# A change to a kernel

A Trainium2 kernel in raw Bass. Each change is traced through the code before it is run; then its result is given, and at the end why.

## The inputs

From the reference program:

~~~python
kernel_name = 'mk_macaron_d1_jaxref_r8_55cd96'
~~~

The reference program's inputs, by name, type and shape:

~~~text
L0_attn_x: float32 [8, 512, 128]
L0_attn_w_qkv: float32 [3072, 128]
L0_attn_w_fproj: float32 [64, 32]
L0_attn_b_fproj: float32 [64]
L0_attn_w_out: float32 [128, 1024]
L0_attn_b_out: float32 [128]
L0_ffn_gate_w: float32 [8, 128]
L0_ffn_we_gate: float32 [8, 128, 128]
L0_ffn_we_up: float32 [8, 128, 128]
L0_ffn_we_down: float32 [8, 128, 128]
L0_ffn_ws_gate: float32 [256, 128]
L0_ffn_ws_up: float32 [256, 128]
L0_ffn_ws_down: float32 [128, 256]
~~~

## The kernel

This version passes the check below. Parts that the changes do not touch are left out, as marked.

~~~python
from contextlib import ExitStack
import concourse.bass as bass
from concourse import mybir
F32 = mybir.dt.float32
F32R = mybir.dt.float32r
BF16 = mybir.dt.bfloat16
I32 = mybir.dt.int32
ALU = mybir.AluOpType
ACT = mybir.ActivationFunctionType
AX = mybir.AxisListType
P = 128
B, T, D = 8, 512, 128
TT = T // P
HEADS, DH = 16, 64
INNER = HEADS * DH
PAIRS = HEADS // 2
# ... lines 17 to 19 left out
CAPACITY = -(-5 * B * T * TOPK // (4 * E))
# ... lines 21 to 30 left out
CHUNKS = B // CB
# ... lines 32 to 48 left out
def ffn_units():
    shared, routed = range(NSH), range(NSH, GROUPS)
    first = [(b, g) for gs in (shared, routed) for b in range(CB) for g in gs]
    return first + [(b, g) for b in range(CB, B) for g in range(GROUPS)]
# ... lines 53 to 67 left out
def macaron(nc, x, w_gate_up, w_down, gate_t, w_qk, w_v, w_out, b_out, fproj, bproj,
            rope, fourier, consts, consts_b, codes, rows, out):
    with ExitStack() as ctx:
# ... lines 71 to 74 left out
        x_tok = sb("x_tok", [P, B, TT, D])
# ... lines 76 to 80 left out
        qk_hi = sb("qk_hi", [P, PAIRS, QK, P], F32R)
        qk_lo = sb("qk_lo", [P, PAIRS, QK, P], F32R)
        v_hi = sb("v_hi", [P, INNER], F32R)
        v_lo = sb("v_lo", [P, INNER], F32R)
        wo = sb("wo", [P, PAIRS, D])
# ... lines 86 to 108 left out
        st_qk = work[:, 0:PAIRS * QK * P].rearrange("p (a b n) -> p a b n", a=PAIRS, b=QK)
# ... lines 110 to 120 left out
        comb_w = sb("comb_w", [P, B * TT, E])
# ... lines 122 to 129 left out
        shifted, exps, probs, others, equal = (routing(n) for n in range(5))
        chosen = route_room[:, 5 * CT * E:7 * CT * E].rearrange("p (w t e) -> p w t e", w=TOPK, e=E)
        neg_max = sb("neg_max", [P, 2, P])
        own_rows = sb("own_rows", [P, TT])
        shift = sb("shift", [P, 2, T], F32R)
# ... lines 135 to 140 left out
        den_d = nc.dram_tensor("den_d", (B * PAIRS, 4, T // 2), F32).ap()
        rec_d = nc.dram_tensor("rec_d", (B * PAIRS, 2, T), F32).ap()
# ... lines 143 to 150 left out
        banks = ctx.enter_context(nc.psum_tensor("banks", [P, 8, T], F32))
        bank = [banks[:, i, :] for i in range(8)]
# ... lines 153 to 160 left out
        def setup_sync(sp):
# ... lines 162 to 172 left out
            for b in range(CB, B):
# ... lines 174 to 177 left out
            sp.dma_start(own_rows[:], rows).then_inc(in_att, 16)
        def attention_weights(sp):
            sp.dma_start(work[:, 0:PAIRS * QK * P], w_qk).then_inc(in_att, 16)
            sp.dma_start(st_v, w_v).then_inc(in_att, 16)
        def setup_act(act):
            act.wait_ge(in_first, 32)
            act.wait_ge(consts_ready, 5)
            for n in range(2 * CB):
                first = n // 2 * 2 * E
                ins = nc.scalar.activation(gate_hl[:, n, first:first + E], gate_w[:], ACT.Copy)
# ... lines 188 to 195 left out
        def gate_up_high(act, n):
            act.wait_ge(in_ffn, 16)
            nc.scalar.activation(gate_up_part(gu_hi[:].rearrange("p g n -> p (g n)"), n), gate_up_part(st_gu, n),
                                 ACT.Copy).then_inc(w_hi_ready, 1)
# ... lines 200 to 264 left out
        def ffn(tag, last, share_d, follow=None):
            s = {n: sem(f"{tag}_{n}") for n in (
                "normed", "xn_ready", "xn_first", "xt_ps", "x_hi_ready", "x_lo_ready", "logits_t", "logits_copied", "logits", "shifted", "exps", "masks", "pos",
# ... lines 268 to 271 left out
            XT, LP = bank[6], bank[7]
# ... lines 273 to 291 left out
            def at_least(eng, sem_, n):
                if n > 0:
                    eng.wait_ge(sem_, n)
# ... lines 295 to 303 left out
            def turned_at(i):
                return next((b for b in range(B) if DOWN_AT[last_of(b)] + 1 == i), None)
            def hid(i):
                return hid_first[i % len(hid_first)] if i < WINDOW else hid_later[i % len(hid_later)]
            def used_by(i):
                return max((n for n in range(i) if hid(n) is hid(i)), default=-1)
# ... lines 310 to 322 left out
            def pe(pe, ahead=None):
                def front(b):
                    if last and b == CB:
                        pe.wait_ge(att["den_copied"], att["ys"])
# ... lines 327 to 330 left out
                    if b >= CB:
                        pe.wait_ge(s["x_lo_ready"], b)
# ... lines 333 to 336 left out
                def logits_t(c):
                    pe.wait_ge(s["x_lo_ready"], CB * (c + 1))
# ... lines 339 to 366 left out
                def gate_up(i):
                    b, g = UNITS[i]
                    pe.wait_ge(s["x_lo_ready"], b + 1)
# ... lines 370 to 388 left out
                def transpose_y(b):
                    pe.wait_ge(s["y_copied"], b + 1)
                    pe.wait_ge(s["x_lo_ready"], fronts_before(b))
                    pe.wait_ge(s["logits_copied"], logits_before(b))
                    at_least(pe, s["x_done"], b)
                    if last and b == 0:
                        pe.wait_ge(att["y_done"], att["ys"])
# ... lines 396 to 400 left out
                def period(i):
# ... lines 402 to 404 left out
                    if turned_at(i) is not None:
                        transpose_y(turned_at(i))
                    if batch_at(i, FRONT_AT) is not None:
# ... lines 408 to 452 left out
            def fronts_before(b):
                return CB + sum(1 for i in range(DOWN_AT[last_of(b)] + 1) if batch_at(i, FRONT_AT) is not None)
            def logits_before(b):
                return 1 + sum(1 for i in range(DOWN_AT[last_of(b)] + 1) if chunk(i)[0] < CHUNKS and chunk(i)[1] == LOGITS_AT)
            def turns_before(b):
                at = next((i for i in range(N) if batch_at(i, FRONT_AT) == b), -1)
                return sum(1 for i in range(at + 1) if turned_at(i) is not None)
            def act(act, ahead=None):
                def tokens(b):
                    c = b // CB
                    if last and b == 0:
                        act.wait_ge(att["xt_ps"], B)
                    act.wait_ge(s["normed"], c + 1)
                    at_least(act, s["xt_ps"], b - 1)
                    for t in range(TT):
                        n = b % CB * TT + t
                        ins = nc.scalar.activation(xn2[b % CB][:, t, :], x_tok[:, b, t, :], ACT.Identity,
                                                   scale=rs_c[:, n:n + 1], bias=shift_c[:, n:n + 1])
                    ins.then_inc(s["xn_ready"], 1)
                def odd_tokens():
                    act.wait_ge(s["normed"], 1)
                    for t in range(TT):
                        n = TT + t
                        ins = nc.scalar.activation(xn2[1][:, t, :], x_tok[:, 1, t, :], ACT.Identity,
                                                   scale=rs_c[:, n:n + 1], bias=shift_c[:, n:n + 1])
                    ins.then_inc(s["xn_first"], 1)
                def x_high(b):
                    act.wait_ge(s["xt_ps"], b + 1)
                    nc.scalar.activation(xh(b), front_ps(b)[:], ACT.Copy).then_inc(s["x_hi_ready"], 1)
                def copy_logits(c):
                    act.wait_ge(s["logits_t"], c + 1)
                    at_least(act, s["logits"], c)
                    nc.scalar.activation(log_t[0:GATE_ROWS], logits_bank(c)[0:GATE_ROWS], ACT.Copy).then_inc(s["logits_copied"], 1)
# ... lines 486 to 488 left out
                def copy_shares(c):
# ... lines 490 to 492 left out
                    nc.scalar.activation(comb_rows, rows_ps(c), ACT.Copy).then_inc(s["rows_ready"], 1)
# ... lines 494 to 497 left out
                def copy_y(b):
                    act.wait_ge(s["down"], last_of(b) + 1)
                    at_least(act, s["yt_ps"], b)
                    nc.scalar.activation(y_f, Y[b % 2][:], ACT.Copy, scale=0.5).then_inc(s["y_copied"], 1)
                def period(i):
# ... lines 503 to 507 left out
                    if batch_at(i, FRONT_AT) is not None:
                        x_high(batch_at(i, FRONT_AT))
                    if batch_at(i, TOKENS_AT) is not None:
# ... lines 511 to 521 left out
                    if turned_at(i + 1) is not None:
# ... lines 523 to 548 left out
            def dve(dve, ahead=None):
# ... lines 550 to 565 left out
                def route(n, c):
# ... lines 567 to 586 left out
                    elif n == 6:
                        routed.mark(tt(probs, exps, per_e(rest), ALU.mult))
                    elif n in (7, 13):
                        routed.mark(reduce(best[:, n // 13], probs if n == 7 else others, AX.X, ALU.max))
                    elif n in (8, 14):
                        routed.mark(tt(equal, probs if n == 8 else others, per_e(best[:, n // 14]), ALU.is_equal))
# ... lines 593 to 598 left out
                    elif n == 12:
                        routed.mark(stt(others, chosen[:, 0], -4.0, probs, ALU.mult, ALU.add))
# ... lines 601 to 603 left out
                    elif n == 19:
                        dve.wait_ge(s["masks"], c + 1)
                        routed.mark(tt(others, probs, mask_b[:], ALU.mult))
# ... lines 607 to 619 left out
                def x_low(b):
                    dve.wait_ge(s["x_hi_ready"], b + 1)
                    tt(xl(b), front_ps(b)[:], xh(b), ALU.subtract).then_inc(s["x_lo_ready"], 1)
# ... lines 623 to 633 left out
                def residual(b):
                    dve.wait_ge(s["yt_ps"], b + 1)
                    xb = x_tok[:, b].rearrange("p t d -> p (t d)")
                    tt(xb, XT[:], xb, ALU.add).then_inc(s["x_done"], 1)
                def period(i):
# ... lines 639 to 643 left out
                    if turned_at(i) is not None:
                        residual(turned_at(i))
                    for n in first_route.get(i, ()):
                        route(n, 0)
                    if batch_at(i, FRONT_AT) is not None:
# ... lines 649 to 672 left out
                elif ahead == "low":
# ... lines 674 to 680 left out
                if not last:
# ... lines 682 to 688 left out
                    dve.wait_ge(in_x, 16 * (B - CB))
# ... lines 690 to 708 left out
            def sync(sp):
# ... lines 710 to 720 left out
                        of = share_d[c, b % CB, :, HALF_E * h:HALF_E * (h + 1), :].unsqueeze(0)
                        sp.dma_start(share[b % 2][:, h], of.broadcast_to([P, TT, HALF_E, P]))\
                          .then_inc(in_share[b % 2][h], 16)
                def store(b):
                    sp.wait_ge(s["x_done"], b + 1)
                    sp.dma_start(out[b].rearrange("(t p) d -> p t d", p=P), x_tok[:, b]).then_inc(stored, 16)
                for c in range(CHUNKS):
                    share_out(c)
                    if last and c == 0:
                        sp.wait_ge(att["den_ps"], att["ys"])
                        att["sync"](sp, True)
                    for b in range(CB * c, CB * (c + 1)):
                        share_in(b)
                        if last and b >= 3:
                            store(b - 3)
                    if not last and c == 1:
                        sp.wait_ge(s["down"], WINDOW)
                        attention_weights(sp)
                if last:
                    for b in range(B - 3, B):
                        store(b)
                    sp.wait_ge(stored, 16 * B)
            return dict(tensor=pe, scalar=act, vector=dve, gpsimd=pool, sync=sync, x_done=s["x_done"], s=s, units=N)
        def attention():
            s = {n: sem(f"att_{n}") for n in (
                "xn_ready", "xt_ps", "x_hi_ready", "x_lo_ready", "k_ps", "qk_ps", "roped",
                "turned", "with_fourier", "k_sum", "q_sum", "k_high", "q_high", "low", "v_ps", "v_ready",
                "max_ps", "maxes", "shift_ps", "shift_ready", "scores", "probs", "o_ps", "o_copied",
                "den_ps", "den_copied", "den_out", "den_in", "rec_ready", "rec_out", "o_ready",
                "y_ps", "y_done", "bias_added", "early_roped", "norms", "last_applied", "late_sum", "early_sum", "early_norm")}
            rec_in = (sem("att_rec_in0"), sem("att_rec_in1"))
            SA, SB, M2 = (banks[:, i:i + 2, :] for i in (0, 2, 4))
            S = (SB, SA, SB, SA)
            O, W, OW = bank[6], bank[7], banks[:, 6:8, :]
            M = (M2, OW, M2, OW)
            KQ, MT, XT = SA, SB[:, 0, 0:P], SB[:, 1, :]
            OWN = (slice(0, DH), slice(DH, P))
            Q, K = 0, 1
            N = B * PAIRS
            HALF = T // 2
            W_ALL = 3 + PAIRS + 2
            PERIODS = range(0, N)
            QK_FROM, V_FROM = -40, -14
            EARLY_NORM_AT = {-15: range(0, 4), -14: range(4, 7), -13: range(7, 10), -12: range(10, 13), -11: range(13, 16)}
            EARLY_FRONT_AT = -9
            EARLY_PART_AT = {-8: (0, K), -7: (0, Q), -5: (1, K), -4: (1, Q), 9: (2, K), 10: (2, Q)}
            EARLY_MAXIMA_AT, EARLY_TURN_AT, EARLY_VALUES_AT = (4, 5, 6, 7), 8, (11, 12, 13)
            EARLY_HIGH_AT = {-1: (0, K), 1: (0, Q), 9: (1, K), 10: (1, Q)}
            STATS_AT = {-6: range(0, 5), -3: range(5, 10), -2: range(10, 15), -1: range(15, 20)}
            SMALL_AT = {0: (1, 2), 1: (3, 4), 2: (5, 6), 11: range(7, 11), 12: range(11, LN_STAGES)}
            END_STATS_AT = {5: range(0, 4), 6: range(4, 8)}
            END_AT = {p: (n,) for n, p in enumerate([p for p in range(7, 28) if p % PAIRS != 4], 1) if n < LN_STAGES}
            def at_least(eng, sem_, n):
                if n > 0:
                    eng.wait_ge(sem_, n)
            ORDER = (2, 3, 0, 1)
            def own_bank(g):
# ... lines 778 to 783 stand in the diff
                return 0 <= g < N
            def value_tile(p):
                n = p + 3
                return (n // (2 * TT), n // TT % 2, n % TT) if 0 <= n < B * 2 * TT else None
            def front_at(p):
                return (p + 4) // PAIRS if (p + 4) % PAIRS == 0 and 1 <= (p + 4) // PAIRS < B else None
            def qk_high(act, b):
                act.wait_ge(in_att, 16 * 6)
                pair = bass.ds(b, 1)
                nc.scalar.activation(qk_hi[:, pair], st_qk[:, pair], ACT.Copy).then_inc(w_hi_ready, 1)
            def qk_low(dve, b):
                dve.wait_ge(w_hi_ready, b + 4)
                pair = bass.ds(b, 1)
                nc.vector.tensor_tensor(qk_lo[:, pair], st_qk[:, pair], qk_hi[:, pair],
                                        ALU.subtract).then_inc(w_lo_ready, 1)
            def sets(g):
                return (g + 1) % SETS
            def early_pe(pe, k):
                if k == EARLY_FRONT_AT:
                    pe.wait_ge(s["early_norm"], 1)
                    pe.wait_ge(ffn1["s"]["rows_ready"], CHUNKS)
                    front(0, W)
                if k in EARLY_PART_AT:
                    g, part = EARLY_PART_AT[k]
                    pe.wait_ge(w_lo_ready, 4 + g)
                    pe.wait_ge(s["x_lo_ready"], 1)
                    if part == K:
                        at_least(pe, s["roped"], g)
                        at_least(pe, s["shift_ready"], g - 1)
                    else:
                        pe.wait_ge(s["early_roped"], g + 1)
                    project(g, part, W).then_inc(s["k_ps" if part == K else "qk_ps"], 1)
                if k in EARLY_MAXIMA_AT:
                    qt = EARLY_MAXIMA_AT.index(k)
                    if qt == 0:
                        pe.wait_ge(s["k_high"], 1)
                        pe.wait_ge(s["q_high"], 1)
                        pe.wait_ge(s["roped"], 2)
                        pe.wait_ge(ffn1["x_done"], B - 1)
                    at_least(pe, s["maxes"], qt)
                    maxima_products(0, qt, banks[:, 6:8, :])
                if k == EARLY_TURN_AT:
                    pe.wait_ge(s["maxes"], TT)
                    nc.tensor.transpose(W[:, 0:P], neg_max[:, 0, :], ident[:]).then_inc(s["shift_ps"], 1)
                if k in EARLY_VALUES_AT:
                    n = EARLY_VALUES_AT.index(k)
                    if n == 0:
                        pe.wait_ge(w_lo_ready, W_ALL)
                        pe.wait_ge(s["roped"], 3)
                    at_least(pe, s["v_ready"], n)
                    value_products(n - len(EARLY_VALUES_AT))
            first_norm = sem("att_first_norm")
            norm_count = Steps(None, first_norm)
            def early_norm(dve, n):
                norm_count.eng = dve
                last = norm_stage(norm_count, n, lambda t: x_tok[:, 0, t, :])
                if last is not None:
                    last.then_inc(s["early_norm"], 1)
            def early_act(act, k):
                if k >= QK_FROM and (k - QK_FROM) % 4 == 0 and (k - QK_FROM) // 4 < PAIRS:
                    qk_high(act, (k - QK_FROM) // 4)
                if k - V_FROM in (0, 1):
                    cols = slice((k - V_FROM) * T, (k - V_FROM + 1) * T)
                    nc.scalar.activation(v_hi[:, cols], st_v[:, cols], ACT.Copy).then_inc(w_hi_ready, 1)
                if k == EARLY_FRONT_AT:
                    act.wait_ge(s["xt_ps"], 1)
                    nc.scalar.activation(x2_hi[:, 0], W, ACT.Copy).then_inc(s["x_hi_ready"], 1)
# ... lines 851 to 855 left out
            def high(act, g, part):
                act.wait_ge(s["k_sum" if part == K else "q_sum"], g + 1)
                nc.scalar.activation(qk_h[:, sets(g), part], turn[:, g % 2, part], ACT.Copy)\
                  .then_inc(s["k_high" if part == K else "q_high"], 1)
            def copy_values(act, p):
                b, half, t = value_tile(p)
                act.wait_ge(s["v_ps"], p + 4)
                at_least(act, s["o_ps"], (b - 1) * PAIRS + (half + 1) * TT)
                nc.scalar.activation(v_all[:, t, half * T:(half + 1) * T], W, ACT.Copy).then_inc(s["v_ready"], 1)
            def maxima_products(g, qt, to):
                for h in range(2):
                    ins = nc.tensor.matmul(to[:, h, :], qk_h[OWN[h], sets(g), Q, qt * P:(qt + 1) * P],
                                           qk_h[OWN[h], sets(g), K, :], start=True, stop=True)
                ins.then_inc(s["max_ps"], 1)
            def value_products(p):
                b, half, t = value_tile(p)
# ... lines 872 to 875 left out
            def maxima_of(g, qt, of):
                return nc.vector.tensor_reduce(neg_max[:, g % 2, qt::DH], of, AX.X, ALU.max, negate=True)
            def spread(g, of):
                return nc.vector.tensor_tensor(shift[:, g % 2, :].rearrange("p (t q) -> p t q", t=TT),
                                               of.unsqueeze(1).broadcast_to([P, TT, P]),
                                               own_rows[:].unsqueeze(2).broadcast_to([P, TT, P]), ALU.mult)
# ... lines 882 to 885 left out
                if n < LN_STAGES - 1:
                    norm_small(steps, n, size)
                else:
                    steps.wait()
                    nc.vector.scalar_tensor_tensor(shift_of[:], mean_of[:], -1.0, rs_of[:], ALU.mult,
                                                   ALU.mult).then_inc(s["norms"], 1)
            def early_dve(dve, k):
                steps.eng = dve
                if k >= QK_FROM and (k - QK_FROM) % 4 == 0 and (k - QK_FROM) // 4 < PAIRS:
                    qk_low(dve, (k - QK_FROM) // 4)
                if k - V_FROM in (0, 1):
                    cols = slice((k - V_FROM) * T, (k - V_FROM + 1) * T)
                    dve.wait_ge(w_hi_ready, 4 + PAIRS + k - V_FROM)
                    nc.vector.tensor_tensor(v_lo[:, cols], st_v[:, cols], v_hi[:, cols],
                                            ALU.subtract).then_inc(w_lo_ready, 1)
                for n in EARLY_NORM_AT.get(k, ()):
                    if n == 0:
                        dve.wait_ge(ffn1["x_done"], 1)
                    early_norm(dve, n)
                if k == EARLY_FRONT_AT:
                    x_low(dve, 0, W)
                if k in EARLY_PART_AT:
                    g, part = EARLY_PART_AT[k]
                    dve.wait_ge(s["k_ps" if part == K else "qk_ps"], g + 1)
                    at_least(dve, s["turned"], 64 * g)
                    at_least(dve, s["low"], g - 1)
                    nc.vector.tensor_tensor(turn[:, g % 2, part], W, rope_t[:, 0, :], ALU.mult)
                    nc.vector.tensor_tensor(side[:, part], W, rope_t[:, 1, :], ALU.mult)\
                      .then_inc(s["early_roped" if part == K else "roped"], 1)
                if k in EARLY_MAXIMA_AT:
                    qt = EARLY_MAXIMA_AT.index(k)
                    dve.wait_ge(s["max_ps"], qt + 1)
                    maxima_of(0, qt, banks[:, 6:8, :]).then_inc(s["maxes"], 1)
                if k == EARLY_TURN_AT:
                    dve.wait_ge(s["shift_ps"], 1)
                    spread(0, W[:, 0:P]).then_inc(s["shift_ready"], 1)
                for n in STATS_AT.get(k, ()):
                    if n % TT == 0:
                        dve.wait_ge(ffn1["x_done"], 2 + n // TT)
                    statistics(dve, n, stats_all, 1)
                for n in SMALL_AT.get(k, ()):
                    small_step(n, LATER, mean_all, rs_all, shift_all)
            def early_pool(pool_, k):
                pool(pool_, k)
            def front(b, to):
                for t in range(TT):
                    ins = nc.tensor.transpose(to[:, t * P:(t + 1) * P], xn[:, t, :], ident[:])
                ins.then_inc(s["xt_ps"], 1)
            def project(g, part, to):
                x = g // PAIRS % 2
                for n, (w, a) in enumerate(((qk_hi, x2_hi), (qk_lo, x2_hi), (qk_hi, x2_lo))):
                    ins = nc.tensor.matmul(to, w[:, g % PAIRS, part, :], a[:, x], start=(n == 0), stop=(n == 2))
                return ins
            def x_low(dve, b, of):
                dve.wait_ge(s["x_hi_ready"], b + 1)
                nc.vector.tensor_tensor(x2_lo[:, b % 2], of, x2_hi[:, b % 2],
# ... lines 942 to 997 stand in the diff
                                               start=False, stop=True)
# ... lines 999 to 1012 stand in the diff
                                               pt[:, g % 2, kt, h * T:(h + 1) * T], start=(kt == ORDER[0]), stop=(kt == ORDER[-1]))
                    if kt == ORDER[1]:
                        ins.then_inc(s["last_applied"], 1)
                    if kt == ORDER[-1]:
                        ins.then_inc(s["o_ps"], 1)
                def denominators(g, p):
# ... lines 1019 to 1026 stand in the diff
                            for a in range(2):
                                c, first = 32 * (2 * h + a), h * T + a * HALF
                                ins = nc.tensor.matmul(den_bank(g)[c:c + 32, 0:HALF], ones_f[:],
                                                       pt[:, g % 2, kt, first:first + HALF], start=(kt == 2), stop=(kt == 3))
# ... lines 1031 to 1038 stand in the diff
                    ins.then_inc(s["y_ps"], 1)
                def period(p):
                    new, nxt, last = p + 3, p + 1, p - 1
                    if exists(nxt):
                        maxima(nxt, 0)
                    if exists(last):
                        scores(last, 2)
                    if exists(nxt):
                        maxima(nxt, 1)
                    if exists(last):
                        scores(last, 3)
                    else:
                        scores(p, 0)
                    if exists(nxt):
                        maxima(nxt, 2)
                    if exists(last):
                        scores(p, 0)
                    else:
                        scores(p, 1)
                    if exists(nxt):
                        maxima(nxt, 3)
                    if exists(last):
                        scores(p, 1)
                    if exists(last):
                        for kt in ORDER:
# ... lines 1064 to 1069 stand in the diff
                        ffn2["tensor"](pe, "logits")
                    if front_at(p) is not None:
                        pe.wait_ge(s["xn_ready"], front_at(p))
                        at_least(pe, s["probs"], p * TT + 1)
# ... lines 1074 to 1081 stand in the diff
                        pe.wait_ge(s["o_copied"], p)
                        pe.wait_ge(s["den_copied"], p - 1)
                        ffn2["tensor"](pe, "fronts")
                if tail is None:
                    pe.wait_ge(ffn1["x_done"], B)
                    for p in PERIODS:
                        period(p)
                    scores(N - 1, 2)
                    scores(N - 1, 3)
                    denominators(N - 2, N - 1)
                    ffn2["tensor"](pe, "turn")
                    for kt in ORDER:
                        apply_v(N - 1, kt)
                elif tail == 0:
                    project_out(N - 4, N)
                elif tail == 1:
                    denominators(N - 1, N)
                elif tail == 3:
                    project_out(N - 3, N)
                elif tail == 5:
                    project_out(N - 2, N)
                elif tail == 10:
                    project_out(N - 1, N)
            def act(act, tail=None):
                def x_high(b):
                    act.wait_ge(s["xt_ps"], b + 1)
                    nc.scalar.activation(x2_hi[:, b % 2], XT, ACT.Copy).then_inc(s["x_hi_ready"], 1)
                def exponentials(g, kt):
                    act.wait_ge(s["scores"], g * TT + kt + 1)
                    if kt == 0:
                        at_least(act, s["early_sum"], g - 1)
                    if kt == 2:
                        at_least(act, s["den_ps"], g - 1)
                    nc.scalar.activation(pt[:, g % 2, kt, :], S[kt].rearrange("p h q -> p (h q)"),
                                         ACT.Exp, scale=QSCALE).then_inc(s["probs"], 1)
                def normalise_tokens(b):
                    late = b - 1 - LATER // TT
                    act.wait_ge(s["norms"], 1 + (late >= 0))
                    act.wait_ge(s["xt_ps"], b)
                    rs_of, shift_of = (rs_end, shift_end) if late >= 0 else (rs_all, shift_all)
                    for t in range(TT):
                        n = (late if late >= 0 else b - 1) * TT + t
# ... lines 1124 to 1129 stand in the diff
                    nc.scalar.activation(o_raw[:, g % 3], o_bank(g), ACT.Copy).then_inc(s["o_copied"], 1)
                def copy_den(g):
                    act.wait_ge(s["den_ps"], g + 1)
                    at_least(act, s["den_out"], 16 * g)
                    nc.scalar.activation(den_rows[:, 0:HALF], den_bank(g)[:, 0:HALF], ACT.Copy).then_inc(s["den_copied"], 1)
                    act.wait_ge(s["den_copied"], g + 1)
                    act.dma_start(den_d[g], den_rows[0:P:32, 0:HALF]).then_inc(s["den_out"], 16)
                def period(p):
                    ahead, last = p + 2, p - 1
                    if exists(last):
                        exponentials(last, 2)
                        exponentials(last, 3)
                    if exists(p):
                        exponentials(p, 0)
                        exponentials(p, 1)
                    if exists(ahead):
                        high(act, ahead, K)
                        high(act, ahead, Q)
                    if exists(last):
                        copy_o(last)
                    if exists(p - 2):
                        copy_den(p - 2)
                    if p == JOIN_LOGITS_AT:
                        ffn2["scalar"](act, "logits")
                    if p == JOIN_TOKENS_AT:
                        ffn2["scalar"](act, "tokens")
                    if p == JOIN_FRONTS_AT:
# ... lines 1157 to 1162 stand in the diff
                        normalise_tokens(front_at(p + 1))
                if tail is None:
                    for p in PERIODS:
                        period(p)
                    exponentials(N - 1, 2)
                    exponentials(N - 1, 3)
                    copy_den(N - 2)
                    ffn2["scalar"](act, "exps")
                    copy_o(N - 1)
                elif tail == 1:
                    copy_den(N - 1)
            def dve(dve, tail=None):
                def rope(g):
                    at_least(dve, s["low"], g - 1)
                    dve.wait_ge(s["turned"], 64 * g)
                    for part, done in ((K, s["k_ps"]), (Q, s["qk_ps"])):
                        dve.wait_ge(done, g + 1)
                        nc.vector.tensor_tensor(turn[:, g % 2, part], KQ[:, part, :], rope_t[:, 0, :], ALU.mult)
                        ins = nc.vector.tensor_tensor(side[:, part], KQ[:, part, :], rope_t[:, 1, :], ALU.mult)
                    ins.then_inc(s["roped"], 1)
                def maxima(g, qt):
                    dve.wait_ge(s["max_ps"], g * TT + qt + 1)
# ... lines 1185 to 1194 stand in the diff
                    nc.vector.reciprocal(rec_c[:, g % 2], den_c[:]).then_inc(s["rec_ready"], 1)
                def late_sum(g):
                    dve.wait_ge(s["last_applied"], g + 1)
                    nc.vector.tensor_tensor(pt[:, g % 2, 2, :], pt[:, g % 2, 2, :], pt[:, g % 2, 3, :],
                                            ALU.add).then_inc(s["late_sum"], 1)
                def residual(g):
                    dve.wait_ge(s["y_ps"], g + 1)
                    dve.wait_ge(s["bias_added"], g // PAIRS + 1)
                    at_least(dve, s["y_done"], g)
                    xb = x_tok[:, g // PAIRS].rearrange("p t d -> p (t d)")
                    nc.vector.tensor_tensor(xb, O, xb, ALU.add).then_inc(s["y_done"], 1)
                def end_norm(p):
                    for t in END_STATS_AT.get(p, ()):
                        statistics(dve, t, stats_c, B - CB)
                    for n in END_AT.get(p, ()):
                        if n == LN_STAGES - 1:
                            steps.wait()
                            steps.mark(nc.vector.tensor_copy(rs_end[:], rs_c[:]))
                        small_step(n, CT, mean_c, rs_c, shift_end)
                def period(p):
                    new, nxt = p + 3, p + 1
                    if exists(nxt):
                        for qt in range(TT):
                            maxima(nxt, qt)
                    if exists(p - 3):
                        reciprocals(p - 3)
                    end_norm(p)
                    if p in JOIN_STATS_AT or p in JOIN_NORM_AT:
# ... lines 1223 to 1238 stand in the diff
                        period(p)
                    ffn2["vector"](dve, "logits")
                    late_sum(N - 1)
                    ffn2["vector"](dve, "experts")
                    reciprocals(N - 3)
                    reciprocals(N - 2)
                    ffn2["vector"](dve, "masks")
                elif tail == 1:
                    residual(N - 4)
                elif tail == 4:
                    residual(N - 3)
                    reciprocals(N - 1)
                elif tail == 6:
                    residual(N - 2)
                elif tail == 11:
                    residual(N - 1)
            def pool(pool, early=None):
                def fourier_part(g, part, roped, n):
                    pool.wait_ge(roped, g + 1)
                    nc.gpsimd.tensor_tensor(turn[:, g % 2, part], turn[:, g % 2, part], fenc[:],
                                            ALU.add).then_inc(s["with_fourier"], 1)
                def turned_part(g, part, done, n):
                    pool.wait_ge(s["turned"], 64 * (g + 1))
                    pool.wait_ge(s["with_fourier"], 2 * g + n)
                    nc.gpsimd.tensor_tensor(turn[:, g % 2, part], turn[:, g % 2, part], side_turned[:, part],
                                            ALU.add).then_inc(done, 1)
                def low(g, part, high):
                    pool.wait_ge(high, g + 1)
                    return nc.gpsimd.tensor_tensor(qk_l[:, sets(g), part], turn[:, g % 2, part], qk_h[:, sets(g), part],
                                                   ALU.subtract)
                def early_sum(g):
                    pool.wait_ge(s["o_ps"], g + 1)
                    pool.wait_ge(s["late_sum"], g + 1)
                    nc.gpsimd.tensor_tensor(pt[:, g % 2, 3, :], pt[:, g % 2, 0, :], pt[:, g % 2, 1, :],
                                            ALU.add).then_inc(s["early_sum"], 1)
                def normalise(g):
                    pool.wait_ge(rec_in[g % 2], 32 * (g // 2 + 1))
                    pool.wait_ge(s["o_copied"], g + 1)
                    at_least(pool, s["y_ps"], g - 1)
                    nc.gpsimd.tensor_tensor(o_t[:, g % 2], o_raw[:, g % 3], rec_all[:, g % 2],
                                            ALU.mult).then_inc(s["o_ready"], 1)
                def bias(b):
                    if b:
                        pool.wait_ge(s["xn_ready"], b)
                    else:
                        pool.wait_ge(ffn1["x_done"], B)
                    nc.gpsimd.tensor_tensor(x_tok[:, b], x_tok[:, b], bo[:].unsqueeze(1).broadcast_to([P, TT, D]),
                                            ALU.add).then_inc(s["bias_added"], 1)
                def period(p):
                    new, ahead = p + 3, p + 2
                    if exists(p) and p % PAIRS == 1:
                        bias(p // PAIRS)
                    if exists(p - 4):
                        normalise(p - 4)
                    if exists(ahead):
                        turned_part(ahead, K, s["k_sum"], 1)
                        turned_part(ahead, Q, s["q_sum"], 2)
                    if exists(p - 1):
                        early_sum(p - 1)
                    if exists(ahead):
                        low(ahead, K, s["k_high"])
                        low(ahead, Q, s["q_high"]).then_inc(s["low"], 1)
                    if exists(new):
                        fourier_part(new, K, s["roped"], 1)
                        fourier_part(new, Q, s["roped"], 2)
                if early is not None:
# ... lines 1305 to 1307 left out
                    elif early == -4:
                        fourier_part(0, Q, s["roped"], 2)
                    elif early == -2:
                        turned_part(0, K, s["k_sum"], 1)
                    elif early == 0:
                        turned_part(0, Q, s["q_sum"], 2)
                        low(0, K, s["k_high"])
                    elif early == 1:
                        low(0, Q, s["q_high"]).then_inc(s["low"], 1)
                    elif early == 4:
                        fourier_part(1, K, s["early_roped"], 1)
                    elif early == 6:
                        fourier_part(1, Q, s["roped"], 2)
# ... lines 1321 to 1325 left out
                low(1, K, s["k_high"])
                low(1, Q, s["q_high"]).then_inc(s["low"], 1)
                fourier_part(2, K, s["early_roped"], 1)
                fourier_part(2, Q, s["roped"], 2)
# ... lines 1330 to 1336 left out
            def sync(sp, tail=False):
                half = DH // 2
                def turn_partitions(g):
                    sp.wait_ge(s["roped"], g + 1)
# ... lines 1341 to 1366 left out
                for p in PERIODS:
                    if exists(p - 3):
# ... lines 1369 to 1371 left out
                    if exists(p + 3):
# ... lines 1373 to 1378 left out
            return dict(tensor=pe, scalar=act, vector=dve, gpsimd=pool, sync=sync, y_done=s["y_done"], ys=N,
                        xt_ps=s["xt_ps"], den_ps=s["den_ps"], den_copied=s["den_copied"], xn_ready=s["xn_ready"],
# ... lines 1381 to 1412 left out
def kernel(L0_attn_x, L0_attn_w_qkv, L0_attn_w_fproj, L0_attn_b_fproj, L0_attn_w_out, L0_attn_b_out,
# ... lines 1414 to 1423 left out
    qk = wqkv[0:QK].reshape(QK, PAIRS, P, D).transpose(3, 1, 0, 2)
# ... lines 1425 to 1441 left out
    before = np.triu(np.ones((P, P), np.float32), 1)
# ... lines 1443 to 1445 left out
    arrays = {
# ... lines 1447 to 1452 left out
        "w_out": a(L0_attn_w_out).reshape(D, PAIRS, P).transpose(2, 1, 0).reshape(P, -1),
# ... lines 1454 to 1469 left out
    out = nc.dram_tensor("out", (B, T, D), F32, kind="ExternalOutput").ap()
# ... lines 1471 to 1473 left out
~~~

## The check

Each version is built for the chip and then run in the instruction-level simulator with its race detector on. The run must end, and the outputs must be finite and agree with the reference within bounds. A version can fail by a data race, a semaphore race, a deadlock, NaN or inf, wrong values, a read of memory that it has not written, or a refusal by the build. The simulator fills memory that was never written with NaN and refuses most reads of bytes that still belong to an earlier tile.

## Change 1, to the kernel above

~~~diff
--- before.py
+++ after.py
@@ -778,6 +778,8 @@
                 return g < N - 2
             def o_bank(g):
                 return bank[4] if own_bank(g) else O
+            def steady(p):
+                return TT + 1 <= p < N - 3
             def den_bank(g):
                 return bank[5] if own_bank(g + 1) else W
             def exists(g):
@@ -942,56 +944,63 @@
                                         ALU.subtract).then_inc(s["x_lo_ready"], 1)
             def pe(pe, tail=None):
                 def values(p):
-                    pe.wait_ge(s["x_lo_ready"], value_tile(p)[0] + 1)
-                    at_least(pe, s["v_ready"], p + 3)
+                    if not steady(p):
+                        pe.wait_ge(s["x_lo_ready"], value_tile(p)[0] + 1)
+                        at_least(pe, s["v_ready"], p + 3)
                     value_products(p)
                 def project_both(g, p):
-                    pe.wait_ge(s["x_lo_ready"], g // PAIRS + 1)
-                    pe.wait_ge(s["roped"], g)
+                    if g % PAIRS == 0 or not steady(p):
+                        pe.wait_ge(s["x_lo_ready"], g // PAIRS + 1)
+                    if not steady(p):
+                        pe.wait_ge(s["roped"], g)
                     at_least(pe, s["probs"], p * TT + 2)
                     project(g, K, KQ[:, K, :]).then_inc(s["k_ps"], 1)
                     project(g, Q, KQ[:, Q, :]).then_inc(s["qk_ps"], 1)
                 def maxima(g, qt):
-                    if qt == 0:
+                    if qt == 0 and not steady(g - 1):
                         pe.wait_ge(s["k_high"], g + 1)
                         pe.wait_ge(s["q_high"], g + 1)
                     if qt == 1:
                         pe.wait_ge(s["v_ready"], min(g + 2, B * 2 * TT))
-                        at_least(pe, s["den_copied"], g - 3)
                         at_least(pe, s["y_done"], g - 5)
-                    else:
+                    elif qt > 0 or not steady(g - 1):
                         pe.wait_ge(s["maxes"], g * TT + (0, 0, 1, 2)[qt])
                     if qt == 0:
-                        at_least(pe, s["o_copied"], g - 2)
+                        if not steady(g - 1):
+                            at_least(pe, s["o_copied"], g - 2)
                         at_least(pe, s["den_copied"], g - 3)
                     maxima_products(g, qt, M[qt])
                 def turn_maxima(g, p):
-                    pe.wait_ge(s["maxes"], (g + 1) * TT)
+                    if not steady(p):
+                        pe.wait_ge(s["maxes"], (g + 1) * TT)
                     at_least(pe, s["probs"], p * TT + 1)
                     nc.tensor.transpose(MT, neg_max[:, g % 2, :], ident[:]).then_inc(s["shift_ps"], 1)
                 def scores(g, kt):
                     n = g * TT + kt
                     if kt == 0:
-                        pe.wait_ge(s["low"], g + 1)
+                        if not steady(g):
+                            pe.wait_ge(s["low"], g + 1)
                         at_least(pe, s["probs"], n - 1)
                     if kt == 0 and g == 0:
                         pe.wait_ge(s["shift_ready"], 1)
                     if kt == 1:
                         at_least(pe, s["probs"], n - 1)
-                        pe.wait_ge(s["roped"], min(g + 3, N))
+                        if not steady(g):
+                            pe.wait_ge(s["roped"], min(g + 3, N))
                     if kt == 2:
+                        pe.wait_ge(s["shift_ready"], min(g + 2, N))
+                        if front_at(g) is not None or not steady(g + 1):
+                            pe.wait_ge(s["x_lo_ready"], min((g + 4) // PAIRS + 1, B))
+                    if kt == 3:
+                        pe.wait_ge(s["roped"], min(g + 4, N))
+                    if kt >= 2 and not steady(g + 1):
                         pe.wait_ge(s["probs"], n - 1)
-                        pe.wait_ge(s["shift_ready"], min(g + 2, N))
-                        pe.wait_ge(s["x_lo_ready"], min((g + 4) // PAIRS + 1, B))
-                    if kt == 3:
-                        pe.wait_ge(s["probs"], n - 1)
-                        pe.wait_ge(s["roped"], min(g + 4, N))
                     keys = slice(kt * P, (kt + 1) * P)
                     for i, (k, q) in enumerate(((qk_h, qk_h), (qk_h, qk_l), (qk_l, qk_h))):
                         for h in range(2):
                             nc.tensor.matmul(S[kt][:, h, :], k[OWN[h], sets(g), K, keys],
                                              q[OWN[h], sets(g), Q, :], start=(i == 0), stop=False)
-                    if kt == 0:
+                    if kt == 0 and not steady(g):
                         pe.wait_ge(s["shift_ready"], g + 1)
                     for h in range(2):
                         ins = nc.tensor.matmul(S[kt][:, h, :], ones_r[OWN[h], :], shift[OWN[h], g % 2, :],
@@ -999,14 +1008,16 @@
                     ins.then_inc(s["scores"], 1)
                 def apply_v(g, kt):
                     if kt == ORDER[0]:
-                        pe.wait_ge(s["probs"], (g + 1) * TT)
-                        pe.wait_ge(s["v_ready"], min(g + TT, B * 2 * TT))
+                        if not steady(g + 1):
+                            pe.wait_ge(s["probs"], (g + 1) * TT)
+                            pe.wait_ge(s["v_ready"], min(g + TT, B * 2 * TT))
                         if own_bank(g):
                             pe.wait_ge(s["maxes"], min((g + 2) * TT + 3, N * TT))
                         else:
                             pe.wait_ge(s["maxes"], min((g + 3) * TT, N * TT))
                             pe.wait_ge(s["y_done"], g - 3)
-                        at_least(pe, s["o_copied"], g)
+                        if not steady(g + 1):
+                            at_least(pe, s["o_copied"], g)
                     for h in range(2):
                         n = 2 * (g % PAIRS) + h
                         ins = nc.tensor.matmul(o_bank(g)[OWN[h], :], v_all[:, kt, n * DH:(n + 1) * DH],
@@ -1019,8 +1030,9 @@
                     if den_bank(g) is W:
                         pe.wait_ge(s["v_ready"], B * 2 * TT)
                         pe.wait_ge(s["maxes"], N * TT)
-                    at_least(pe, s["den_copied"], g)
-                    pe.wait_ge(s["late_sum"], g + 1)
+                    if not steady(p):
+                        at_least(pe, s["den_copied"], g)
+                        pe.wait_ge(s["late_sum"], g + 1)
                     pe.wait_ge(s["early_sum"], g + 1)
                     for kt in (2, 3):
                         for h in range(2):
@@ -1031,8 +1043,10 @@
                     ins.then_inc(s["den_ps"], 1)
                 def project_out(g, p):
                     pe.wait_ge(s["o_ready"], g + 1)
-                    pe.wait_ge(s["o_copied"], min(p, N))
-                    at_least(pe, s["y_done"], g)
+                    pe.wait_ge(s["maxes"], min((p + 2) * TT, N * TT))
+                    if not steady(p):
+                        pe.wait_ge(s["o_copied"], min(p, N))
+                        at_least(pe, s["y_done"], g)
                     for t in range(TT):
                         ins = nc.tensor.matmul(O[:, t * P:(t + 1) * P], o_t[:, g % 2, t * P:(t + 1) * P],
                                                wo[:, g % PAIRS, :], start=True, stop=True)
@@ -1064,6 +1078,8 @@
                             apply_v(last, kt)
                     if exists(p - 2):
                         denominators(p - 2, p)
+                    if exists(p - 4):
+                        project_out(p - 4, p)
                     if exists(nxt):
                         turn_maxima(nxt, p)
                     if p == JOIN_LOGITS_AT:
@@ -1074,8 +1090,6 @@
                         front(front_at(p), XT)
                     if exists(new) and new > 0:
                         project_both(new, p)
-                    if exists(p - 4):
-                        project_out(p - 4, p)
                     if value_tile(p):
                         values(p)
                     if p == JOIN_FRONTS_AT:
@@ -1124,6 +1138,12 @@
                         ins = nc.scalar.activation(xn[:, t, :], x_tok[:, b, t, :], ACT.Identity,
                                                    scale=rs_of[:, n:n + 1], bias=shift_of[:, n:n + 1])
                     ins.then_inc(s["xn_ready"], 1)
+                def spread_maxima(g):
+                    act.wait_ge(s["shift_ps"], g + 1)
+                    at_least(act, s["scores"], (g - 1) * TT)
+                    for t in range(TT):
+                        ins = nc.scalar.activation(shift[:, g % 2, t * P:(t + 1) * P], MT, ACT.Copy, scale=own_rows[:, t:t + 1])
+                    ins.then_inc(s["shift_ready"], 1)
                 def copy_o(g):
                     act.wait_ge(s["o_ps"], g + 1)
                     at_least(act, s["o_ready"], g - 2)
@@ -1157,6 +1177,8 @@
                         ffn2["scalar"](act, "high")
                     if front_at(p) is not None:
                         x_high(front_at(p))
+                    if exists(p + 1):
+                        spread_maxima(p + 1)
                     if value_tile(p):
                         copy_values(act, p)
                     if front_at(p + 1) is not None:
@@ -1185,10 +1207,6 @@
                     if qt == 0:
                         at_least(dve, s["shift_ps"], g - 1)
                     maxima_of(g, qt, M[qt]).then_inc(s["maxes"], 1)
-                def spread_maxima(g):
-                    dve.wait_ge(s["shift_ps"], g + 1)
-                    at_least(dve, s["scores"], (g - 1) * TT)
-                    spread(g, MT).then_inc(s["shift_ready"], 1)
                 def reciprocals(g):
                     dve.wait_ge(s["den_in"], 16 * (g + 1))
                     at_least(dve, s["rec_out"], 16 * (g - 1))
@@ -1223,16 +1241,14 @@
                         ffn2["vector"](dve, p)
                     if exists(p - 1):
                         late_sum(p - 1)
-                    if exists(nxt):
-                        spread_maxima(nxt)
+                    if exists(p - 4):
+                        residual(p - 4)
                     if p == JOIN_FRONTS_AT:
                         ffn2["vector"](dve, "low")
                     if front_at(p) is not None:
                         x_low(dve, front_at(p), XT)
                     if exists(new) and new > 0:
                         rope(new)
-                    if exists(p - 4):
-                        residual(p - 4)
                 if tail is None:
                     dve.wait_ge(ffn1["x_done"], B)
                     for p in PERIODS:
~~~

### Trace

**Step 1. Hunks in order.**
- H1: adds `steady(p)`, with TT=4 and N=64, so 5 <= p < 61.
- H2, `values`, `project_both`, `maxima`, `turn_maxima`, `scores`: in steady periods drops waits on `x_lo_ready`, `v_ready`, `roped`, `k_high`, `q_high`, `maxes`, `o_copied`, `low`, `probs`, `shift_ready`. Banks 0-7.
- H3, `apply_v`: drops `probs`, `v_ready`, `o_copied`. Bank 4.
- H4, `denominators`: drops `den_copied`, `late_sum`. Bank 5.
- H5, `project_out`: adds a `maxes` wait, drops `o_copied`, `y_done`. Bank 6.
- H6 and H7: `project_out` moves ahead of `turn_maxima`.
- H8 to H10: `spread_maxima` moves from Vector to Scalar as four `ACT.Copy` with `scale=own_rows[:, t:t + 1]`; buffers `MT` (bank 2) and `shift`.
- H11: on Vector, `residual(p - 4)` moves ahead of `x_low` and `rope`.

**Step 2. PE order in period p.** It is maxima(p+1,0), scores(p-1,2), maxima(p+1,1), scores(p-1,3), maxima(p+1,2), scores(p,0), maxima(p+1,3), scores(p,1), apply_v(p-1), denominators(p-2), project_out(p-4), turn_maxima(p+1), front, project_both(p+3), values(p). Scalar order is exponentials(p-1,2..3), (p,0..1), high(p+2), copy_o(p-1), copy_den(p-2), x_high, spread(p+1), copy_values(p), normalise_tokens.

**Step 3. `maxima(g,0)` without `k_high`, `q_high`.** First steady case is g=6, in period 5. Does anything still order it after high(6), issued in Scalar period 4? The `probs` waits of period 4 stop at exp(4,1), just before high(6), so they do not. The kept line `at_least(pe, s["den_copied"], g - 3)` asks for 3, which is copy_den(2), in Scalar period 4 after high(6) and copy_o(3). The PSUM page of the Trainium skill gives Scalar's queue as strict FIFO, so high and copy_o precede it. The same count covers the dropped `o_copied` of 4. At g=61, den_copied 58 is copy_den(57) of period 59, after high(61). The order holds.

**Step 4. `maxima(g,0)` and `turn_maxima` without `maxes`.** Who now guarantees Vector finished reading banks 4 and 5 for g-1? `pe.wait_ge(s["maxes"], min((p + 2) * TT, N * TT))` in project_out of period p=g-2 asks for 4g, exactly the old value for maxima(g,0). For g=6 that is period 4, where p-4=0 exists. In period p it is also (g+1)*TT for turn_maxima(p+1), issued right after it; this is why project_out moved up. The first steady p, 5, has its own project_out(1).

**Step 5. `maxima(g,1)`, banks 6 and 7.** It keeps v_ready g+2 and y_done g-5; values(g-2) reaches g+2 and residual(g-6) reaches g-5. The removed `den_copied` of qt 1 is made by qt 0 of the same g. Nothing is missing.

**Step 6. `scores`, middle trip g=20.**
- kt 0: `low` 21 dropped. scores(19,3) waited `roped` 23, meaning rope(22), whose `at_least(dve, s["low"], g - 1)` asked for 21. Covered. `shift_ready` 21 was asked by scores(19,2).
- kt 1: `roped` 23 was asked by scores(19,3).
- kt 2: `probs` 81 dropped; turn_maxima(21) in period 20 asked for 20*4+1 = 81. Bank 2 also needs Scalar's spread read to finish: kept `shift_ready` 22 is spread(21).
- kt 3: `probs` 82 was asked by project_both(23) in period 20; `roped` 24 is kept.
- `x_lo_ready` is kept where `front_at(g)` is set (4, 12, 20, ...); between those its value does not change.

At the edge g=60, `steady(61)` is false and the old waits return. At g=4, steady(5): turn_maxima(5) asked for 17 and project_both(7) for 18, the values dropped.

**Step 7. `values` and `project_both`.** values(p) needs v_ready p+3, asked by maxima(p+1,1). Batch b starts at p=8b-3, one period after front at 8b-4; scores(8b-4,2) in that period waits for that batch's `x_lo_ready`. project_both's roped p+3 was asked by scores(p-1,3). Is bank 7 free of Vector's read of maxima(p+1,3)? project_out's new wait says yes.

**Step 8. `apply_v(p-1)`.** probs 4p: scores(p,1) asks for n-1 = 4p. v_ready p+3: maxima(p+1,1). o_copied p-1: maxima(p+1,0) asks den_copied p-2, and copy_den(p-3) follows copy_o(p-2) on Scalar. Its `maxes` wait for the bank 4 read stays.

**Step 9. `denominators(p-2)`.** den_copied p-2 is asked by maxima(p+1,0). `late_sum` p-1 stands inside Pool's early_sum(p-2), which waits for it before incrementing `early_sum`; that wait stays. Bank W is used only from g=61, at p=63, which is not steady.

**Step 10. `project_out(p-4)`.** y_done p-4 was asked by maxima(p+1,1). Vector's read of bank 6 by maxima(p+1,3) ended by the new wait. For p of 61 to 63 the old waits remain; o_copied p comes from apply_v(p-1), issued earlier on PE.

**Step 11. Deadlock from the moves.** Does project_out wait on anything later in PE period p? o_ready p-3 is normalise(p-4), at the start of Pool period p; earlier Pool work needs roped p+3, o_ps p-1 and high(p+1), all from period p-1. `maxes` needs only Vector's four reductions at its period start. Scalar spread waits `shift_ps` p+2; PE goes on to front and values without needing spread. x_high stands before spread and needs front, which waits xn_ready of the previous Scalar period. Vector residual needs y_ps, now earlier on PE. No cycle shows. The JOIN constants and ffn2 bodies are partly left out, so they cannot be fully traced.

**Step 12. Spread on Scalar.** Value: shift[p, tP+q] = MT[p,q]*own_rows[p,t], as in `spread`. The ScalarE page of the Trainium skill allows a [128,1] scale pointer and PSUM input; `copy_y` already uses Copy with a scale, though an immediate. The skill does not say that Copy refuses a pointer scale. `own_rows` arrives under `in_att`; Scalar's `qk_high` waits 96 on it. Some of the other contributions to that count are left out.

WAR: slot g%2 was last read by scores(g-2,3), count (g-1)*4, matching `at_least(act, s["scores"], (g - 1) * TT)`. `shift_ready` is first raised by Vector for g=0; PE waits for 1 in scores(0,0) before turn_maxima(1), so Scalar's increments follow. Bank 2 is read by Scalar while PE and Vector use bank 3 (XT): different banks.

**Step 13. Waits lost on Vector.** Spread's `shift_ps` wait is gone there; maxima's `at_least(dve, s["shift_ps"], g - 1)` guards neg_max itself, and rope, x_low and residual carry their own. residual(8) at p=12 needs bias(1), from Pool period 9.

**Step 14. Forecast.** Every dropped wait was found implied by another. The riskiest access is maxima(g,0) reading `qk_h` and overwriting bank 4 without its own waits; `at_least(pe, s["den_copied"], g - 3)` closes it. Residual doubt lies in the pointer scale on Copy and the unseen join code. The version is expected to pass.

Verdict before the run: it passes the check (chance of passing: 85 in 100).

### Result

The version passed the check. It also gave the right result on a Trainium2 chip.

## Why change 1 passed

A near version failed with a data race:

~~~text
PsumBankConflict: PSUM bank conflict (core 0): PE WRITE(banks) and the earlier DVE READ(banks) both use PSUM bank 6, partitions 0-31, and nothing orders them: the earlier instruction is DVE instruction #494 and engine PE is only synchronized with DVE instructions through #493.
Prior Instruction I-4926 : DVE TensorReduce wait:S[att_max_ps]>=28 out=[dt.float32@neg_max_set+3:[[256, 128], [64, 2]]] in=[dt.float32@banks_set+3072:[[4096, 128], [512, 2], [1, 512]]] op=AluOpType.max axis=AxisListType.X negate=True  update:S[att_maxes]++1
[cut]
~~~

From that version to this one:

~~~diff
--- before.py
+++ after.py
@@ -972,5 +972,6 @@
                     maxima_products(g, qt, M[qt])
                 def turn_maxima(g, p):
-                    pe.wait_ge(s["maxes"], (g + 1) * TT)
+                    if not steady(p):
+                        pe.wait_ge(s["maxes"], (g + 1) * TT)
                     at_least(pe, s["probs"], p * TT + 1)
                     nc.tensor.transpose(MT, neg_max[:, g % 2, :], ident[:]).then_inc(s["shift_ps"], 1)
@@ -1043,6 +1044,6 @@
                 def project_out(g, p):
                     pe.wait_ge(s["o_ready"], g + 1)
+                    pe.wait_ge(s["maxes"], min((p + 2) * TT, N * TT))
                     if not steady(p):
-                        pe.wait_ge(s["maxes"], min((p + 2) * TT, N * TT))
                         pe.wait_ge(s["o_copied"], min(p, N))
                         at_least(pe, s["y_done"], g)
~~~

PE skips many direct waits in periods 5 to 60 (`TT + 1 <= p < N - 3`). The tightest place is `project_out(1, 5)`, which overwrites `O`, bank 6. Vector's reduction for `maxima(6, 3)` reads `M[3]`, banks 6 and 7, in the same period. Before it, `apply_v(4, ...)` waits for `maxes` only up to (4+2)*4+3 = 27. The line that covers the last reduction is `pe.wait_ge(s["maxes"], min((p + 2) * TT, N * TT))`, which asks for 28.

The near version skipped that wait in steady periods and kept it in `turn_maxima`, which comes after `project_out`. Its message names DVE #494, waiting on `att_max_ps` >= 28 = 6*4+3+1, so it is `maxima(6, 3)`. PE was synchronized only through #493, likely the reduction that raises `maxes` to 27. The PE write is cut from the message, but in period 5 `project_out(1, 5)` is the only write of bank 6 that PE issues after `maxima(6, 3)` and before the wait for 28 in `turn_maxima`.

Moved ahead of `turn_maxima`, the wait also serves that transpose, and, in the next period, `maxima(g, 0)`: that is issued in period g-1, and in period g-2 the wait asks for 4g.

The rule is the PSUM page's: two engines must not touch one bank and quadrant at once. The race detector's message reports a breach of it.

The trace in hindsight. The forecast was right. Steps 4 and 10 decided it: step 10 names bank 6, the read by `maxima(p+1,3)` and the new wait, which is the near version's fault. Step 14 is false in two places. It says of `qk_h` and the overwrite of bank 4 that the `den_copied` line "closes it". That line covers `high` and `copy_o` on Scalar; Vector's reads of bank 4 are covered by the `maxes` wait, as step 4 had it. Step 14 also ranked that access above bank 6, where the margin was one count, 27 against 28. It also says that every dropped wait was found implied by another, but the `o_copied` count of p that `project_out` drops in steady periods is not implied, since `copy_o(p-1)` runs in Scalar period p. That wait is simply not needed there: `o_bank(g)` is bank 4 for every g below 62, so `copy_o` does not read bank 6. The result settles the doubts of steps 11 and 12: the pointer scale on `ACT.Copy` is accepted, `own_rows` is ordered, and the join code does not deadlock. Those had rested on left-out lines or an unstated rule.

To carry over. When direct waits are dropped because another wait implies them, check in issue order that the implying wait stands before the first access it must protect, and that its count reaches the last reader of that bank (28 here, not 27).
